# A change to a kernel

A Trainium2 kernel in Tile. Each change is traced through the code before it is run; then its result is given, and at the end why.

## The inputs

The reference program's inputs, by name, type and shape:

~~~text
x: float32 [4, 64, 256, 256]
L0_conv_c1_w: float32 [64, 64, 3, 3]
L0_conv_c1_b: float32 [64]
L0_conv_c2_w: float32 [128, 64]
L0_conv_c2_b: float32 [128]
L0_conv_sh_w: float32 [64, 1, 1, 3]
L0_conv_sh_b: float32 [64]
L0_conv_sv_w: float32 [64, 1, 3, 1]
L0_conv_sv_b: float32 [64]
L0_conv_gate_w: float32 [3, 64]
L0_conv_e0_w1: float32 [2, 64]
L0_conv_e0_b1: float32 [2]
L0_conv_e0_w2: float32 [2, 64]
L0_conv_e0_b2: float32 [2]
L0_conv_e0_w3: float32 [64, 2]
L0_conv_e0_b3: float32 [64]
L0_conv_e1_w1: float32 [4, 64]
L0_conv_e1_b1: float32 [4]
L0_conv_e1_w2: float32 [4, 64]
L0_conv_e1_b2: float32 [4]
L0_conv_e1_w3: float32 [64, 4]
L0_conv_e1_b3: float32 [64]
L0_conv_e2_w1: float32 [8, 64]
L0_conv_e2_b1: float32 [8]
L0_conv_e2_w2: float32 [8, 64]
L0_conv_e2_b2: float32 [8]
L0_conv_e2_w3: float32 [64, 8]
L0_conv_e2_b3: float32 [64]
L0_conv_proj_w: float32 [64, 64]
L0_conv_proj_b: float32 [64]
L1_conv_w1: float32 [64, 64, 3, 3]
L1_conv_b1: float32 [64]
L1_conv_gamma1: float32 [64]
L1_conv_beta1: float32 [64]
L1_conv_w2: float32 [64, 64, 3, 3]
L1_conv_b2: float32 [64]
L1_conv_gamma2: float32 [64]
L1_conv_beta2: float32 [64]
~~~

## The kernel

This version passes the check below.

~~~python
from collections import defaultdict
from contextlib import ExitStack
from itertools import zip_longest
import concourse.bass as bass
import concourse.tile as tile
from concourse import bass_isa, mybir
from concourse._compat import with_exitstack
F32 = mybir.dt.float32
F32R = mybir.dt.float32r
AF = mybir.ActivationFunctionType
ALU = mybir.AluOpType
AX = mybir.AxisListType
PSUM = bass.MemoryType.PSUM
DRAM = bass.MemoryType.DRAM
B, C, H, W = 4, 64, 256, 256
P = 128
NPAIR = H // 2
NSKEW = NPAIR + 1
PW = W + 2
GP = 2
GF = GP * W
NG = NPAIR // GP
NOCT = NG // 2
CG = 4
CPAIR = CG * GP
NCH = NG // CG
LOWS = (2, 4, 8)
NLOW = sum(LOWS)
GN_EPS = 1e-5
BN_EPS = 1e-5
KEEP = 14
QMAX = 127.0
ROUND = 12582912.0
@with_exitstack
def conv_preact_kernel(ctx: ExitStack, tc: tile.TileContext, io, col128, colset, col64):
    nc = tc.nc
    x_s = io["x"].rearrange("b c (two r) w -> b (c two) (r w)", two=2)
    out_v = io["out"].rearrange("b c (r two) w -> b two c r w", two=2)
    const = ctx.enter_context(tc.tile_pool(name="const", bufs=1))
    stat = ctx.enter_context(tc.tile_pool(name="stat", bufs=2))
    ring = ctx.enter_context(tc.tile_pool(name="ring", bufs=3))
    psum = ctx.enter_context(tc.tile_pool(name="psum", bufs=1, space=PSUM))
    dram = ctx.enter_context(tc.tile_pool(name="dram", bufs=1, space=DRAM))
    BANKS = {"c": 2, "a": 2, "p": 2, "k": 2}
    def bank(tag, name):
        return psum.tile([P, GP, W], F32, tag=tag, name=name, bufs=BANKS[tag])
    t1_d = [dram.tile([P, NPAIR, W], F32, name=f"t1_d{b}") for b in range(B)]
    y_d = [dram.tile([P, NPAIR, W], F32, name=f"y_d{b}") for b in range(B)]
    y_v = [t.rearrange("(par c) (q half) w -> half par c q w", par=2, half=2) for t in y_d]
    h1_d = [dram.tile([P, NSKEW, W], F32, name=f"h1_d{b}") for b in range(B)]
    h2_d = [dram.tile([P, NPAIR, W], F32, name=f"h2_d{b}") for b in range(B)]
    def flat(t):
        return t.rearrange("p a b -> p (a b)")
    def chunk_in(name):
        return ring.tile([P, CPAIR + 3, PW], F32, tag="in", name=name)
    def dense_in(name, n):
        return flat(chunk_in(name))[:, 0 : n * W].rearrange("p (a b) -> p a b", b=W)
    layers = ExitStack()
    def split_tiles(pool, name):
        tiles = [
            [pool.tile([P, CPAIR + 1, PW], F32R, name=f"half_{name}{i}{j}", bufs=1) for j in range(2)]
            for i in range(2)
        ]
        for t in (*tiles[0], *tiles[1]):
            nc.gpsimd.memset(t.bitcast(F32)[:, :, 0 : PW : PW - 1], 0.0)
        return tiles
    halves = split_tiles(layers.enter_context(tc.tile_pool(name="halves1", bufs=1)), "1")
    work = layers.enter_context(tc.tile_pool(name="work", bufs=2))
    def chunk_out(name, tag, bufs):
        return work.tile([P, CPAIR, W], F32, tag=tag, name=name, bufs=bufs)
    low = work.tile([P, NG // 4, GF], F32, name="low", bufs=1)
    plan = defaultdict(list)
    def at(step, order, call, *args):
        plan[step, order].append((call, args))
    eps = const.tile([P, 1], F32, name="eps")
    nc.vector.memset(eps, GN_EPS)
    eps_bn = const.tile([P, 1], F32, name="eps_bn")
    nc.vector.memset(eps_bn, BN_EPS)
    ones = const.tile([P, P], F32, name="ones")
    nc.vector.memset(ones, 1.0)
    zeros = const.tile([P, PW], F32, name="zeros")
    nc.vector.memset(zeros, 0.0)
    m128 = const.tile([P, io["m128"].shape[1]], F32, name="m128")
    def c128(name):
        return m128[:, col128[name][0] : col128[name][1]]
    def conv_weights(w):
        return w.rearrange("p (k m o) -> p k m o", k=3, m=2)
    def column(name, n=1):
        return const.tile([P, n], F32, name=name)
    av = const.tile([P, 3, C], F32, name="av")
    sv_sum, sh_sum, sh_bias, tap_bias = (column(n) for n in ("sv_sum", "sh_sum", "sh_bias", "tap_bias"))
    end, ends = column("end", 2), column("ends", 2)
    outer = const.tile([P, 2, W], F32, name="outer")
    wk = const.tile([P, 2, 2, 32], F32, name="wk")
    both = const.tile([P, P], F32, name="both")
    k_bias = column("k_bias")
    pw3 = const.tile([P, C], F32, name="pw3")
    pb3 = column("pb3", 3)
    wq = {n: const.tile([P, 6 * P], F32R, name=f"{n}_q") for n in ("w1", "w2")}
    w_scale = {n: column(f"scale_{n}") for n in ("w1", "w2")}
    sh = c128("sh")
    def weights():
        mset_t = chunk_out("mset", "o", 3)
        mset = flat(mset_t)[:, 0 : io["mset"].shape[1]]
        nc.sync.dma_start(mset, io["mset"])
        m64_t = chunk_out("m64", "o", 3)
        m64 = flat(m64_t)[0:C, 0 : io["m64"].shape[1]]
        nc.sync.dma_start(m64, io["m64"])
        def cset(name):
            return mset[:, colset[name][0] : colset[name][1]]
        def c64(name):
            return m64[:, col64[name][0] : col64[name][1]]
        nc.vector.tensor_tensor(flat(av), cset("c2_a"), cset("sv"), ALU.mult)
        nc.vector.tensor_reduce(sv_sum, c128("sv"), AX.X, ALU.add)
        nc.vector.tensor_reduce(sh_sum, sh, AX.X, ALU.add)
        nc.vector.tensor_scalar(sh_bias, sh_sum, c128("c2_ba"), c128("sh_b"), ALU.mult, ALU.add)
        nc.vector.tensor_scalar(tap_bias, sv_sum, sh_bias, c128("sv_b"), ALU.mult, ALU.add)
        for i in range(2):
            nc.vector.tensor_scalar(end[:, i : i + 1], sh[:, 2 * i : 2 * i + 1], c128("c2_ba"), None, ALU.mult)
        nc.vector.tensor_scalar(ends, end, sv_sum, None, ALU.mult)
        for i in range(2):
            o = outer[:, i, :]
            nc.vector.tensor_scalar(o, zeros[:, 0:W], sh_bias, None, ALU.add)
            nc.vector.tensor_tensor(o[:, 0 : W : W - 1], o[:, 0 : W : W - 1], end, ALU.subtract)
            nc.vector.tensor_scalar(o, o, c128("sv")[:, 2 * i : 2 * i + 1], None, ALU.mult)
        nc.vector.memset(wk, 0.0)
        ps = bank("k", "ps_wk")
        nc.tensor.matmul(ps[:, 0, 0:NLOW], c64("c2_k"), c64("w2_t")[:, 0:NLOW], start=True, stop=True)
        for s in range(2):
            half = slice(s * C, s * C + C)
            for i in range(2):
                o = 16 * (i ^ s)
                nc.vector.tensor_copy(wk[half, s, i, o : o + NLOW], ps[half, 0, 0:NLOW])
        nc.vector.memset(both, 0.0)
        ps = bank("p", "ps_kb")
        nc.tensor.matmul(ps[:, 0, 0:1], c64("w2_t"), c64("c2_bk"), start=True, stop=True)
        nc.vector.tensor_tensor(k_bias, ps[:, 0, 0:1], c128("e_b2"), ALU.add)
        ps = bank("k", "ps_pw3")
        nc.tensor.matmul(ps[:, 0, 0:C], c64("w3"), c64("proj_t")[:, 0:C], start=True, stop=True)
        nc.vector.tensor_copy(pw3, ps[:, 0, 0:C])
        ps = bank("p", "ps_pb3")
        nc.tensor.matmul(ps[:, 0, 0:3], c64("proj_t"), c64("b3"), start=True, stop=True)
        nc.vector.tensor_copy(pb3, ps[:, 0, 0:3])
        for name in ("w1", "w2"):
            w = cset(name)
            top = stat.tile([P, 1], F32, tag="s1", name=f"top_{name}")
            nc.vector.tensor_reduce(top, w, AX.X, ALU.max, apply_absolute_value=True)
            top_all = stat.tile([P, 1], F32, tag="s2", name=f"top_all_{name}")
            nc.gpsimd.partition_all_reduce(top_all, top, P, bass_isa.ReduceOp.max)
            scale = w_scale[name]
            nc.vector.tensor_scalar(scale, top_all, 1.0 / QMAX, None, ALU.mult)
            inv = stat.tile([P, 1], F32, tag="s3", name=f"inv_{name}")
            nc.vector.reciprocal(inv, scale)
            nc.vector.tensor_scalar(w, w, inv, ROUND, ALU.mult, ALU.add)
            nc.vector.tensor_scalar(w, w, ROUND, None, ALU.subtract)
            nc.vector.tensor_scalar(wq[name], w, QMAX, -QMAX, ALU.min, ALU.max)
    def combine(mv, n, avg, eps_t, out, name):
        mean = out[:, 0:1]
        ps = bank("k", f"ps_m_{name}")
        nc.tensor.matmul(ps[:, 0, 0:n], avg, mv[:, :, 0], start=True, stop=True)
        nc.vector.tensor_reduce(mean, ps[:, 0, 0:n], AX.X, ALU.add)
        nc.vector.tensor_scalar(mean, mean, 1.0 / n, None, ALU.mult)
        d = stat.tile([P, n], F32, tag="cd", name=f"d_{name}")
        nc.vector.tensor_scalar(d, mv[:, :, 0], mean, None, ALU.subtract)
        nc.vector.tensor_tensor(d, d, d, ALU.mult)
        nc.vector.tensor_tensor(d, d, mv[:, :, 1], ALU.add)
        yield
        ps = bank("p", f"ps_v_{name}")
        nc.tensor.matmul(ps[:, 0, 0:n], avg, d, start=True, stop=True)
        var = stat.tile([P, 1], F32, tag="cv", name=f"var_{name}")
        nc.vector.tensor_reduce(var, ps[:, 0, 0:n], AX.X, ALU.add)
        nc.scalar.activation(var, var, AF.Sqrt, bias=eps_t, scale=1.0 / n)
        nc.vector.reciprocal(out[:, 1:2], var)
    def group_norm(st, avg, out, name):
        mv = stat.tile([P, 1, 2], F32, tag="mv", name=f"mv_{name}")
        nc.vector.bn_aggr(mv[:, 0, :], flat(st))
        yield
        yield from combine(mv, 1, avg, eps, out, name)
    def convolve(ps, w, tiles, i, n, matrices=(0, 1)):
        w = conv_weights(w)
        terms = [(kx, m, t) for m in matrices for kx in range(3) for t in tiles]
        for j, (kx, m, t) in enumerate(terms):
            nc.tensor.matmul(
                ps[:, 0:n, :],
                w[:, kx, m, :],
                t[:, i + m : i + m + n, kx : kx + W],
                start=(j == 0),
                stop=(j == len(terms) - 1),
            )
    def prepare(halves, y, k, a=0, e=CPAIR + 1, do=("upper", "lower")):
        upper, lower = (t[:, a:e, 1 : 1 + W] for t in halves[k % 2])
        if "upper" in do:
            nc.scalar.activation(upper, y[:, a:e, :], AF.Copy)
        if "lower" in do:
            nc.vector.tensor_tensor(lower, y[:, a:e, :], upper.bitcast(F32), ALU.subtract)
    gn1, gn2, c1s, c1_bias = {}, {}, {}, {}
    bn1 = const.tile([P, B, 2], F32, name="bn1")
    bn2 = const.tile([P, B, 2], F32, name="bn2")
    st_x, x_in = {}, {}
    def stats_load(b, k, tag, bufs):
        x_in[b, k] = chunk_out(f"xs_in_{b}_{k}", tag, bufs)
        nc.sync.dma_start(flat(x_in[b, k]), x_s[b][:, k * CPAIR * W : (k + 1) * CPAIR * W])
    def stats_group(b, g):
        if g == 0:
            st_x[b] = stat.tile([P, NG, 6], F32, tag="st_x", name=f"st_x{b}")
        t = x_in[b, g // CG]
        i = g % CG * GP
        nc.vector.bn_stats(st_x[b][:, g, :], t[:, i : i + GP, :])
    def stats_end(b):
        own = stat.tile([P, 2], F32, tag="gx", name=f"gx_{b}")
        yield from group_norm(st_x.pop(b), c128("avgx"), own, f"x{b}")
        yield
        gn1[b] = stat.tile([P, 2], F32, tag="gn1", name=f"gn1_{b}")
        ps = bank("k", f"ps_gx_{b}")
        nc.tensor.matmul(ps[:, 0, 0:2], c128("from_x"), own, start=True, stop=True)
        nc.vector.tensor_copy(gn1[b], ps[:, 0, 0:2])
        c1s[b] = stat.tile([P, 3, 3, C], F32, tag="c1s", name=f"c1s_{b}")
        nc.vector.tensor_scalar(
            c1s[b].rearrange("p a b c -> p (a b c)"), c128("c1"), gn1[b][:, 1:2], None, ALU.mult
        )
        for half in (slice(0, C), slice(C, P)):
            nc.vector.tensor_reduce(both[half, half], c1s[b][half].rearrange("p a b c -> p c (a b)"), AX.X, ALU.add)
        yield
        ps = bank("p", f"ps_cb_{b}")
        nc.tensor.matmul(ps[:, 0, 0:1], both, gn1[b][:, 0:1], start=True, stop=True)
        c1_bias[b] = stat.tile([P, 1], F32, tag="c1b", name=f"c1b_{b}")
        nc.vector.tensor_tensor(c1_bias[b], c128("c1_b"), ps[:, 0, 0:1], ALU.subtract)
    xs_of, hs, xss, k_sb, pooled, open_c, open_a = {}, {}, {}, {}, {}, {}, {}
    finished = mybir.DependencyInfo(mybir.DependencyClass.Sync, mybir.DependencyReason.DATA)
    tick = column("tick")
    last, ticked = [], []
    def divide():
        ins = nc.gpsimd.memset(tick, 0.0)
        tc.add_manual_dep(ins.ins, last[0].ins.name, finished, reason="bank change")
        ticked[:] = [ins]
    def quarter(ps, out_half, in_half, w, rhs, at_out, **flags):
        o, i = (slice(h * C, h * C + C) for h in (out_half, in_half))
        ins = nc.tensor.matmul(ps[o, at_out[0] : at_out[1], :], w[i], rhs[i], **flags)
        if ticked:
            tc.add_manual_dep(ins.ins, ticked.pop().ins.name, finished, reason="bank change")
        last[:] = [ins]
    def rounds(*lists):
        for calls in zip_longest(*lists):
            for call in calls:
                if call:
                    quarter(*call[0], **call[1])
    def front_alloc(b, k):
        xs_of[b, k] = chunk_in(f"x_{b}_{k}")
    def front_load(b, k):
        x = xs_of[b, k]
        for half, slot, first, n in ((0, 2, 0, CG + 1), (0, 3, 1, CG), (1, 0, -1, CG + 1), (1, 3, 2, CG)):
            row = 2 * k * CPAIR + first
            if row < 0:
                row, slot, n = row + 4, slot + 2, n - 1
            n = min(n, (H - 1 - row) // 4 + 1)
            nc.sync.dma_start(
                x[half * C : half * C + C, slot : slot + 2 * n - 1 : 2, 1 : 1 + W],
                io["x"][b][:, row : row + 4 * n - 3 : 4, :],
            )
    def front_pad(b, k):
        x, mean = xs_of[b, k], gn1[b][:, 0:1]
        edges = zeros[:, 0 : 2 * CPAIR + 6].rearrange("p (a b) -> p a b", b=2)
        nc.gpsimd.tensor_scalar(x[:, :, 0 : PW : PW - 1], edges, mean, None, ALU.add)
        if k == 0:
            nc.gpsimd.tensor_scalar(x[C:P, 0, :], zeros[C:P], mean[C:P], None, ALU.add)
        if k == NCH - 1:
            nc.gpsimd.tensor_scalar(x[0:C, CPAIR + 2, :], zeros[0:C], mean[0:C], None, ALU.add)
    def conv_tile(b, n, t, in_half, first, last):
        ps, x = open_c[n, t], xs_of[b, n // 2]
        i = 4 * (n % 2) + 2
        terms = {
            (0, 0): ([(1, i), (2, i + 1)], [(0, i), (1, i + 1)]),
            (0, 1): ([(0, i - 2)], [(2, i + 1)]),
            (1, 0): ([(0, i + 1)], [(2, i + 2)]),
            (1, 1): ([(1, i + 1), (2, i)], [(0, i + 1), (1, i)]),
        }[t, in_half]
        lists = []
        for out_half in range(2):
            calls = [(ky, kx, slot) for ky, slot in terms[out_half] for kx in range(3)]
            lists.append(
                [
                    (
                        (ps, out_half, in_half, c1s[b][:, ky, kx, :], x[:, slot : slot + 3 : 2, kx : kx + W], (0, GP)),
                        dict(start=(first and i == 0), stop=(last and i == len(calls) - 1)),
                    )
                    for i, (ky, kx, slot) in enumerate(calls)
                ]
            )
        return lists
    def front_conv_a(b, n):
        if n == 0:
            pooled[b] = stat.tile([P, NG], F32, tag="pooled", name=f"pooled_{b}")
        for t in range(2):
            open_c[n, t] = bank("c", f"ps_c_{b}_{n}_{t}")
        rounds(*conv_tile(b, n, 0, 0, True, False), *conv_tile(b, n, 1, 1, True, False))
    def front_conv_b(b, n):
        rounds(*conv_tile(b, n, 1, 0, False, True), *conv_tile(b, n, 0, 1, False, True))
        for t in range(2):
            h = hs[b, n, t] = work.tile([P, GP, W], F32, tag=f"h{t}", name=f"h_{b}_{n}_{t}", bufs=5)
            nc.scalar.activation(flat(h), flat(open_c.pop((n, t))), AF.Gelu, bias=c1_bias[b])
    def taps_lists(b, n, slot, in_half, first, last):
        ps = open_a[n, slot]
        own = [(hs[b, n, t], (0, GP), 0) for t in range(2)]
        above = [(hs[b, n - 1, 1], (0, 1), 1)] if n > 0 else []
        above += [(hs[b, n, 1], (1, 2), 0)]
        below = [(hs[b, n, 0], (0, 1), 1)]
        below += [(hs[b, n + 1, 0], (1, 2), 0)] if n < NOCT - 1 else []
        terms = {
            (0, 0): ([(1, [own[0]])], [(1, [own[1]])]),
            (0, 1): ([(2, [own[0]]), (0, above)], [(0, [own[0]]), (2, [own[1]])]),
            (1, 0): ([(0, [own[1]]), (2, below)], [(0, [own[0]]), (2, [own[1]])]),
            (1, 1): ([(1, [own[1]])], [(1, [own[0]])]),
        }[slot, in_half]
        lists = []
        for out_half in range(2):
            calls = [(tap, *piece) for tap, pieces in terms[out_half] for piece in pieces]
            lists.append(
                [
                    (
                        (ps, out_half, in_half, av[:, tap, :], h[:, q : q + to[1] - to[0], :], to),
                        dict(start=(first and i == 0), stop=(last and i == len(calls) - 1)),
                    )
                    for i, (tap, h, to, q) in enumerate(calls)
                ]
            )
        return lists
    def front_taps_a(b, n):
        for slot in range(2):
            open_a[n, slot] = bank("a", f"ps_a_{b}_{n}_{slot}")
        rounds(*taps_lists(b, n, 1, 0, True, False), *taps_lists(b, n, 0, 1, True, False))
    def front_taps_b(b, n):
        rounds(*taps_lists(b, n, 0, 0, False, True), *taps_lists(b, n, 1, 1, False, True))
        for slot in range(2):
            ps = open_a.pop((n, slot))
            t = work.tile([P, GP, W], F32, tag="t", name=f"t_{b}_{n}_{slot}")
            nc.scalar.activation(flat(t), flat(ps), AF.Identity, bias=tap_bias, scale=sh[:, 1:2])
            nc.vector.scalar_tensor_tensor(
                t[:, :, 1:W], ps[:, :, 0 : W - 1], sh[:, 0:1], t[:, :, 1:W], ALU.mult, ALU.add
            )
            nc.vector.scalar_tensor_tensor(
                t[:, :, 0 : W - 1], ps[:, :, 1:W], sh[:, 2:3], t[:, :, 0 : W - 1], ALU.mult, ALU.add
            )
            nc.vector.tensor_tensor(
                t[:, :, 0 : W : W - 1],
                t[:, :, 0 : W : W - 1],
                ends.unsqueeze(1).to_broadcast([P, GP, 2]),
                ALU.subtract,
            )
            if (n, slot) in ((0, 0), (NOCT - 1, 1)):
                edge = t[0:C, slot, :]
                nc.vector.tensor_tensor(edge, edge, outer[0:C, slot, :], ALU.subtract)
            g = 2 * n + slot
            xss[b, g] = work.tile([P, GF], F32, tag="xs", name=f"xs_{b}_{g}", bufs=6)
            nc.scalar.activation(xss[b, g], flat(t), AF.Gelu, accum_out=pooled[b][:, g : g + 1])
    def front_k(b, j):
        ps = bank("k", f"ps_k_{b}_{j}")
        for t in range(2):
            for q in range(4):
                nc.tensor.matmul(
                    flat(ps)[32 * q : 32 * q + 32],
                    wk[:, q % 2, t, :],
                    flat(hs[b, 2 * j + q // 2, t]),
                    start=(t == 0),
                    stop=(t == 1),
                )
        k_sb[b, j] = work.tile([P, GF], F32, tag="k", name=f"k_{b}_{j}")
        nc.scalar.activation(k_sb[b, j], flat(ps), AF.Identity, bias=k_bias)
    def front_proj(b, n):
        pss = [bank("p", f"ps_p_{b}_{n}_{slot}") for slot in range(2)]
        proj = c128("proj")
        rounds(
            *(
                [((pss[i], i ^ s, i, proj, xss[b, 2 * n + s].rearrange("p (a b) -> p a b", b=W), (0, GP)), dict(start=True, stop=True))]
                for i in range(2)
                for s in range(2)
            )
        )
        k, i = n // 2, 4 * (n % 2) + 2
        for slot in range(2):
            t1 = xs_of[b, k][:, i + slot : i + slot + 3 : 2, 1 : 1 + W]
            nc.vector.tensor_tensor(t1, pss[slot], t1, ALU.add)
        if n % 2 == 1:
            nc.sync.dma_start(t1_d[b][:, k * CPAIR : (k + 1) * CPAIR, :], xs_of[b, k][:, 2 : CPAIR + 2, 1 : 1 + W])
    def front_q(b, j):
        ps = bank("k", f"ps_q_{b}_{j}")
        for q in range(4):
            nc.tensor.matmul(
                flat(ps)[32 * q : 32 * q + 32], c128("e_w1"), xss.pop((b, 4 * j + q)), start=True, stop=True
            )
        nc.vector.scalar_tensor_tensor(low[:, j, :], flat(ps), c128("e_b1"), k_sb.pop((b, j)), ALU.add, ALU.mult)
    wm, out_bias, ys, st_y = {}, {}, {}, {}
    def gate(b):
        psum_t = stat.tile([P, 1], F32, tag="s1", name=f"psum_{b}")
        nc.vector.tensor_reduce(psum_t, pooled.pop(b), AX.X, ALU.add)
        spread = stat.tile([P, P], F32, tag="spread", name=f"spread_{b}", bufs=1)
        nc.vector.tensor_scalar(spread, ones, psum_t, 1.0 / (H * W), ALU.mult, ALU.mult)
        yield
        ps = bank("k", f"ps_g_{b}")
        nc.tensor.matmul(ps[:, 0, 0:3], spread, c128("gate"), start=True, stop=True)
        lg = stat.tile([P, 3], F32, tag="lg", name=f"lg_{b}")
        nc.vector.tensor_copy(lg, ps[:, 0, 0:3])
        mx = stat.tile([P, 1], F32, tag="s2", name=f"mx_{b}")
        nc.vector.tensor_reduce(mx, lg, AX.X, ALU.max)
        nc.vector.tensor_scalar(lg, lg, mx, None, ALU.subtract)
        g = stat.tile([P, 3], F32, tag="gate", name=f"gate_{b}")
        nc.scalar.activation(g, lg, AF.Exp)
        tot = stat.tile([P, 1], F32, tag="s3", name=f"tot_{b}")
        nc.vector.tensor_reduce(tot, g, AX.X, ALU.add)
        nc.vector.reciprocal(tot, tot)
        nc.vector.tensor_scalar(g, g, tot, None, ALU.mult)
        keep = stat.tile([P, 3], F32, tag="keep", name=f"keep_{b}")
        beat = stat.tile([P, 2], F32, tag="beat", name=f"beat_{b}")
        for e in range(3):
            for n, o in enumerate(j for j in range(3) if j != e):
                nc.vector.tensor_tensor(
                    beat[:, n : n + 1], g[:, o : o + 1], g[:, e : e + 1], ALU.is_ge if o < e else ALU.is_gt
                )
            nc.vector.tensor_tensor(keep[:, e : e + 1], beat[:, 0:1], beat[:, 1:2], ALU.mult)
        nc.vector.tensor_scalar(keep, keep, -1.0, 1.0, ALU.mult, ALU.add)
        nc.vector.tensor_tensor(g, g, keep, ALU.mult)
        wm[b] = stat.tile([P, 4, C], F32, tag="wm", name=f"wm_{b}")
        for i in range(4):
            pick = stat.tile([P, 3], F32, tag="pick", name=f"pick_{b}_{i}")
            nc.vector.tensor_tensor(pick, g, c128(f"of_{i}"), ALU.mult)
            row = stat.tile([P, 1], F32, tag="row", name=f"row_{b}_{i}")
            nc.vector.tensor_reduce(row, pick, AX.X, ALU.add)
            nc.vector.tensor_scalar(wm[b][:, i, :], pw3, row, None, ALU.mult)
        pick = stat.tile([P, 3], F32, tag="pick", name=f"pick_{b}_b")
        nc.vector.tensor_tensor(pick, g, pb3, ALU.mult)
        out_bias[b] = stat.tile([P, 1], F32, tag="ob", name=f"ob_{b}")
        nc.vector.tensor_reduce(out_bias[b], pick, AX.X, ALU.add)
        nc.vector.tensor_tensor(out_bias[b], out_bias[b], c128("proj_b"), ALU.add)
    def out_load(b, k):
        ys[b, k] = chunk_out(f"y_{b}_{k}", "o", 3)
        nc.sync.dma_start(ys[b, k], t1_d[b][:, k * CPAIR : (k + 1) * CPAIR, :])
    def out_groups(b, j):
        if j == 0:
            st_y[b] = stat.tile([P, NG, 6], F32, tag="st_y", name=f"st_y{b}")
        k, slot = j // 2, j % 2
        pss = []
        for i in range(2):
            ps = bank("p", f"ps_o_{b}_{j}_{i}")
            rows = slice(i * C, i * C + C)
            w = wm[b][rows, 2 * slot : 2 * slot + 2, :]
            nc.tensor.matmul(flat(ps), flat(w), low[rows, k, :], start=True, stop=True)
            pss.append(ps)
        for i, ps in enumerate(pss):
            g = 2 * j + i
            y = ys[b, k][:, 4 * i + slot : 4 * i + slot + 3 : 2, :]
            nc.vector.scalar_tensor_tensor(y, ps, out_bias[b], y, ALU.add, ALU.add)
            nc.vector.bn_stats(st_y[b][:, g, :], y)
            if g % CG == CG - 1:
                y = ys.pop((b, k))
                for half in range(2):
                    for slot in range(2):
                        nc.sync.dma_start(
                            y_v[b][half, slot ^ half][:, k * CG : (k + 1) * CG],
                            y[half * C : half * C + C, slot : CPAIR - 1 + slot : 2],
                        )
    def out_end(b):
        gn2[b] = const.tile([P, 3], F32, name=f"gn2_{b}")
        yield from group_norm(st_y.pop(b), c128("avg4"), gn2[b][:, 0:2], f"y{b}")
        nc.vector.tensor_scalar(gn2[b][:, 2:3], gn2[b][:, 0:1], gn2[b][:, 1:2], -1.0, ALU.mult, ALU.mult)
    y_in, h_out, st_h = {}, {}, {}
    def conv1_load(b, k):
        y = y_in[b, k] = dense_in(f"yn_{b}_{k}", CPAIR + 1)
        a = 1 if k == 0 else 0
        nc.sync.dma_start(y[:, a : CPAIR + 1, :], y_d[b][:, k * CPAIR + a - 1 : (k + 1) * CPAIR, :])
    def conv1_prepare(b, k):
        y = y_in[b, k]
        a = 1 if k == 0 else 0
        if k == 0:
            nc.gpsimd.memset(y[:, 0, :], 0.0)
        nc.scalar.activation(y[:, a:, :], y[:, a:, :], AF.Identity, bias=gn2[b][:, 2:3], scale=gn2[b][:, 1:2])
        prepare(halves, y, k, do=("upper",))
    def conv1_lower(b, k):
        prepare(halves, y_in.pop((b, k)), k, do=("lower",))
    def conv1(b, s):
        if s == 0:
            st_h[b] = stat.tile([P, NG + 1, 6], F32, tag="st_h", name=f"st_h{b}")
        k, i = s // CG, s % CG * GP
        st = st_h[b]
        ps = bank("ca"[s % 2], f"ps_h_{b}_{s}")
        if s < NG:
            if i == 0:
                h_out[b] = chunk_out(f"h1_{b}_{k}", "s", 2)
            h = h_out[b][:, i : i + GP, :]
            convolve(ps, wq["w1"], halves[k % 2], i, GP)
            nc.scalar.activation(h, ps, AF.Identity, bias=c128("b1"), scale=w_scale["w1"])
            if s == 0:
                nc.vector.bn_stats(st[0:C, NG, :], h[0:C, 0, :])
                nc.vector.bn_stats(st[:, 0, :], h[:, 1, :])
            else:
                nc.vector.bn_stats(st[:, s, :], h)
            if s % CG == CG - 1:
                nc.scalar.dma_start(h1_d[b][:, k * CPAIR : (k + 1) * CPAIR, :], h_out.pop(b))
        else:
            h = stat.tile([P, 1, W], F32, tag="h_end", name=f"h_end_{b}")
            convolve(ps, wq["w1"], halves[(NCH - 1) % 2], CPAIR, 1, (0,))
            nc.scalar.activation(h, ps[:, 0:1, :], AF.Identity, bias=c128("b1"), scale=w_scale["w1"])
            nc.vector.bn_stats(st[C:P, NG, :], h[C:P, 0, :])
            nc.scalar.dma_start(h1_d[b][:, NPAIR:NSKEW, :], h)
            nc.vector.bn_aggr(bn1[:, b, :], flat(st_h.pop(b)))
    for k in range(NCH):
        stats_load(0, k, *(("s", 2), ("o", 3))[k % 2])
        if k == 0:
            nc.sync.dma_start(m128, io["m128"])
        for g in range(k * CG, (k + 1) * CG):
            stats_group(0, g)
    for k in range(2):
        front_alloc(0, k)
        front_load(0, k)
    weights()
    for _ in stats_end(0):
        pass
    for k in range(2):
        front_pad(0, k)
    def at_each(places, chain):
        for place in places:
            at(*place, next, chain, None)
    F_STEPS = NOCT
    CONV1 = B * F_STEPS
    def plan_front(b):
        t = b * F_STEPS
        for k in range(NCH):
            if b > 0 or k >= 2:
                at(t + 2 * k - 1, 0, front_alloc, b, k)
                at(t + 2 * k - 1, 0, front_pad, b, k)
                at(t + 2 * k - 1, 0, front_load, b, k)
        for n in range(NOCT):
            at(t + n, 2, front_conv_a, b, n)
            at(t + n, 3, divide)
            at(t + n, 5, front_conv_b, b, n)
            at(t + n + 2, 6, front_taps_a, b, n)
            at(t + n + 2, 7, divide)
            at(t + n + 2, 9, front_taps_b, b, n)
            at(t + n + 3, 4, front_proj, b, n)
        for j in range(NG // 4):
            at(t + 2 * j + 3, 4, front_k, b, j)
            at(t + 2 * j + 4, 8, front_q, b, j)
        at_each(((t + NOCT + 2, 5), (t + NOCT + 2, 8)), gate(b))
    def plan_stats(b, t, per):
        for k in range(NCH):
            at(t + int((k - 1) * CG / per), 11, stats_load, b, k, "s", 2)
        for g in range(NG):
            at(t + int(g / per), 10, stats_group, b, g)
        e = t + int(NG / per) + 1
        at_each(((e, 10), (e + 1, 4), (e + 1, 8), (e + 2, 4), (e + 2, 8)), stats_end(b))
    def plan_out(b, t, per, order):
        for k in range(NCH):
            at(max(t + int((k - 1.5) * 2 / per) - 1, t - 2), 5, out_load, b, k)
        for j in range(NG // 2):
            at(t + int(j / per), order, out_groups, b, j)
        e = t + int(NG / 2 / per) + 1
        at_each(((e, 10), (e + 1, 4), (e + 1, 8)), out_end(b))
    def plan_conv1(b):
        t = CONV1 + b * (NG + 1)
        for k in range(NCH):
            at(CONV1 - 1 + 2 * k if b == 0 and k < 3 else t + 4 * k - 9, 0, conv1_load, b, k)
            at(t + (-1, 2)[k] if b == 0 and k < 2 else t + 4 * k - 4, 1, conv1_prepare, b, k)
            at(t + (-1, 2)[k] if b == 0 and k < 2 else t + 4 * k - 4, 10, conv1_lower, b, k)
        for s in range(NG + 1):
            at(t + s, 2, conv1, b, s)
    for b in range(B):
        plan_front(b)
        if b < B - 1:
            plan_stats(b + 1, b * F_STEPS + 1, 2.5)
        plan_out(b, (b + 1) * F_STEPS + 3, 1 if b < B - 1 else 0.25, 7)
        plan_conv1(b)
    with tc.manual_schedule(
        engines={mybir.EngineType.PE, mybir.EngineType.SP, mybir.EngineType.DVE, mybir.EngineType.Pool}
    ):
        for key in sorted(plan):
            for call, args in plan[key]:
                call(*args)
    def bn_affine(mv, gamma, beta, out, name):
        ms = stat.tile([P, 2], F32, tag="ms", name=f"ms_{name}")
        for _ in combine(mv, B, c128("avg2"), eps_bn, ms, name):
            pass
        nc.vector.tensor_tensor(out[:, 0:1], ms[:, 1:2], c128(gamma), ALU.mult)
        t = stat.tile([P, 1], F32, tag="s1", name=f"t_{name}")
        nc.vector.tensor_tensor(t, ms[:, 0:1], out[:, 0:1], ALU.mult)
        nc.vector.tensor_tensor(out[:, 1:2], c128(beta), t, ALU.subtract)
    h_in = {}
    chunks = [(b, k) for b in range(B) for k in range(NCH)]
    def conv2_load(i):
        b, k = chunks[i]
        h = h_in[i] = dense_in(f"h_{b}_{k}", CPAIR + 1)
        nc.sync.dma_start(h, h1_d[b][:, k * CPAIR : (k + 1) * CPAIR + 1, :])
    def conv2_prepare(i):
        b, k = chunks[i]
        h = h_in.pop(i)
        cuts = (0, GP + 1, CPAIR + 1) if i == 0 else (0, CPAIR + 1)
        for a, e in zip(cuts, cuts[1:]):
            nc.scalar.activation(h[:, a:e, :], h[:, a:e, :], AF.Relu, bias=ss1[:, 1:2], scale=ss1[:, 0:1])
            if k == 0 and a == 0:
                nc.gpsimd.memset(h[C:P, 0, :], 0.0)
            if k == NCH - 1:
                nc.gpsimd.memset(h[0:C, CPAIR, :], 0.0)
            prepare(halves2, h, k, a, e)
    for i in range(2):
        conv2_load(i)
    ss1 = const.tile([P, 2], F32, name="ss1")
    bn_affine(bn1, "g1", "be1", ss1, "bn1")
    layers.close()
    kept = ctx.enter_context(tc.tile_pool(name="kept", bufs=1, reuse_waits="tile"))
    halves_pool = ExitStack()
    halves2 = split_tiles(
        halves_pool.enter_context(tc.tile_pool(name="halves2", bufs=1, reuse_waits="tile")), "2"
    )
    conv2_prepare(0)
    h2 = {}
    def chunk_h2(b, k):
        h2[b, k] = kept.tile([P, CPAIR, W], F32, tag="h2", name=f"h2_{b}_{k}", bufs=KEEP)
        return h2[b, k]
    for i, (b, k) in enumerate(chunks):
        if k == 0:
            st = stat.tile([P, NG, 6], F32, tag="st_h", name=f"st_h2_{b}")
        h = chunk_h2(b, k)
        for n in range(CG):
            if n == 0 and i + 2 < len(chunks):
                conv2_load(i + 2)
            if n == 0 and i + 1 < len(chunks):
                conv2_prepare(i + 1)
            ps = bank("ca"[n % 2], f"ps_h2_{b}_{k}_{n}")
            convolve(ps, wq["w2"], halves2[k % 2], n * GP, GP)
            o = h[:, n * GP : (n + 1) * GP, :]
            nc.scalar.activation(o, ps, AF.Identity, bias=c128("b2"), scale=w_scale["w2"])
            nc.vector.bn_stats(st[:, k * CG + n, :], o)
        if i < len(chunks) - KEEP:
            nc.scalar.dma_start(h2_d[b][:, k * CPAIR : (k + 1) * CPAIR, :], h)
            del h2[b, k]
        if k == NCH - 1:
            nc.vector.bn_aggr(bn2[:, b, :], flat(st))
    steps = chunks[-KEEP:] + chunks[:-KEEP]
    shift = const.tile([P, B], F32, name="shift")
    ss2 = const.tile([P, 2], F32, name="ss2")
    y_of = {}
    halves_pool.close()
    end = ctx.enter_context(tc.tile_pool(name="end", bufs=2, reuse_waits="tile"))
    AHEAD = 4
    def end_load(i):
        b, k = steps[i]
        if i % 5 < 3:
            y_of[i] = dense_in(f"y_end_{b}_{k}", CPAIR)
        else:
            y_of[i] = end.tile([P, CPAIR, W], F32, tag="y", name=f"y_end_{b}_{k}")
        nc.sync.dma_start(y_of[i], y_d[b][:, k * CPAIR : (k + 1) * CPAIR, :])
    for i in range(AHEAD):
        end_load(i)
    bn_affine(bn2, "g2", "be2", ss2, "bn2")
    for b in range(B):
        nc.vector.tensor_scalar(shift[:, b : b + 1], gn2[b][:, 2:3], ss2[:, 1:2], None, ALU.add)
    for i, (b, k) in enumerate(steps):
        if i + AHEAD < len(steps):
            end_load(i + AHEAD)
        y, h = y_of.pop(i), h2.pop((b, k))
        v = end.tile([P, CPAIR, W], F32, tag="v", name=f"v_{b}_{k}")
        nc.scalar.activation(v, y, AF.Identity, bias=shift[:, b : b + 1], scale=gn2[b][:, 1:2])
        nc.vector.scalar_tensor_tensor(h, h, ss2[:, 0:1], v, ALU.mult, ALU.add)
        nc.vector.scalar_tensor_tensor(h, h, 0.0, y, ALU.max, ALU.add)
        for par in range(2):
            nc.sync.dma_start(out_v[b, par][:, k * CPAIR : (k + 1) * CPAIR, :], h[par * C : (par + 1) * C])
        j = i - 3 + KEEP
        if i >= 3 and j < len(steps):
            b2, k2 = steps[j]
            nc.sync.dma_start(chunk_h2(b2, k2), h2_d[b2][:, k2 * CPAIR : (k2 + 1) * CPAIR, :])
def _packed(parts, rows):
    import numpy as np
    at, cols, n = {}, [], 0
    for name, a in parts.items():
        a = np.asarray(a).reshape(rows, -1)
        at[name] = (n, n + a.shape[1])
        cols.append(a)
        n += a.shape[1]
    return np.ascontiguousarray(np.concatenate(cols, axis=1)), at
def _layout(a):
    import numpy as np
    f = np.float32
    def pair(t, taps):
        z = np.zeros_like(t[..., 0, :])
        return np.concatenate(
            [np.stack([z if k is None else t[..., k, :] for k in outs], -2) for outs in taps]
        )
    N = None
    TO_SKEWED = (((N, 0), (0, 1)), ((1, 2), (2, N)))
    TO_ALIGNED = (((1, 0), (0, N)), ((N, 2), (2, 1)))
    def conv(w, how):
        t = w.transpose(1, 3, 2, 0)
        return np.stack([pair(t, taps) for taps in how], 2)
    def twice(v):
        return np.concatenate([v, v])
    def diagonal(m):
        z = np.zeros_like(m)
        return np.concatenate([np.concatenate([m, z], 1), np.concatenate([z, m], 1)])
    def rank_rows(v):
        v = np.concatenate([v, np.zeros((16 - NLOW, v.shape[1]), f)])
        return np.tile(v, (8, 1))
    e = [{k: np.asarray(a[f"L0_conv_e{i}_{k}"]) for k in ("w1", "b1", "w2", "b2", "w3", "b3")} for i in range(3)]
    l0 = {k[8:]: np.asarray(v) for k, v in a.items() if k.startswith("L0_conv_")}
    l1 = {k[8:]: np.asarray(v) for k, v in a.items() if k.startswith("L1_conv_")}
    w1, w2 = (np.concatenate([x[k] for x in e]) for k in ("w1", "w2"))
    w3 = np.concatenate([x["w3"] for x in e], axis=1)
    low_b1, low_b2 = (np.concatenate([x[k] for x in e])[:, None] for k in ("b1", "b2"))
    sv = l0["sv_w"].reshape(C, 3)
    c2_a = l0["c2_w"][:C].T
    expert = np.repeat(np.arange(3), LOWS)
    of = np.zeros((4, 2, 2, 2, 16, 3), f)
    for i, (group, half) in enumerate(((0, 0), (1, 0), (1, 1), (0, 1))):
        of[i, :, group, half, np.arange(NLOW), expert] = 1.0
    chan = np.arange(P) % C
    m128 = {
        "c1": twice(l0["c1_w"].transpose(1, 2, 3, 0)),
        "e_w1": diagonal(np.concatenate([w1.T, np.zeros((C, 16 - NLOW), f)], 1)),
        "proj": twice(l0["proj_w"].T),
        "avg4": (chan[:, None] // 2 == chan[None] // 2).astype(f) / 4,
        "avg2": (chan[:, None] == chan[None]).astype(f) / 2,
        "avgx": (np.arange(P)[:, None] // 4 == np.arange(P)[None] // 4).astype(f) / 4,
        "from_x": (np.arange(P)[:, None] == 2 * chan[None]).astype(f),
        "gate": twice(l0["gate_w"].T),
        **{f"of_{i}": of[i] for i in range(4)},
        "sh": twice(l0["sh_w"].reshape(C, 3)),
        "sv": twice(sv),
        "e_b1": rank_rows(low_b1), "e_b2": rank_rows(low_b2),
        "c1_b": twice(l0["c1_b"]), "c2_ba": twice(l0["c2_b"][:C]), "sh_b": twice(l0["sh_b"]),
        "sv_b": twice(l0["sv_b"]), "proj_b": twice(l0["proj_b"]),
        "b1": twice(l1["b1"]), "g1": twice(l1["gamma1"]), "be1": twice(l1["beta1"]),
        "b2": twice(l1["b2"]), "g2": twice(l1["gamma2"]), "be2": twice(l1["beta2"]),
    }
    mset = {
        "w1": conv(l1["w1"], TO_SKEWED), "w2": conv(l1["w2"], TO_ALIGNED),
        "c2_a": twice(np.stack([c2_a] * 3, 1)), "sv": twice(np.stack([sv.T] * C)),
    }
    m64 = {
        "c2_k": np.tile(l0["c2_w"][C:], (1, 2)),
        "c2_bk": l0["c2_b"][C:],
        "w2_t": rank_rows(w2).T,
        "w3": rank_rows(w3.T).T,
        "proj_t": np.tile(l0["proj_w"].T, (1, 2)),
        "b3": np.stack([x["b3"] for x in e], 1),
    }
    return _packed(m128, P), _packed(mset, P), _packed(m64, C)
def kernel(**inputs):
    import numpy as _np
    import concourse.bacc as _bacc
    from concourse.bass_utils import run_bass_kernel_spmd as _run
    (m128, col128), (mset, colset), (m64, col64) = _layout(inputs)
    arrays = {"x": _np.ascontiguousarray(inputs["x"]), "m128": m128, "mset": mset, "m64": m64}
    nc = _bacc.Bacc("TRN2", target_bir_lowering=False, num_devices=1, dynamic_dma_scratch_size=1024)
    io = {n: nc.dram_tensor(f"in_{n}", a.shape, F32, kind="ExternalInput").ap() for n, a in arrays.items()}
    io["out"] = nc.dram_tensor("out_0", (B, C, H, W), F32, kind="ExternalOutput").ap()
    with tile.TileContext(nc) as tc:
        conv_preact_kernel(tc, io, col128, colset, col64)
    r = _run(nc, [{f"in_{n}": a for n, a in arrays.items()}], core_ids=[0])
    return r.results[0]["out_0"]
~~~

## The check

Each version is built for the chip and then run in the instruction-level simulator with its race detector on. The run must end, and the outputs must be finite and agree with the reference within bounds. A version can fail by a data race, a semaphore race, a deadlock, NaN or inf, wrong values, a read of memory that it has not written, or a refusal by the build. The simulator fills memory that was never written with NaN and refuses most reads of bytes that still belong to an earlier tile. Tile gives a tile its slot at its first write; tiles of one tag take their slots in the order in which the code first writes them, while other ready work may be reordered; a deadlock over slots is found when the kernel is built. The race detector takes semaphore waits and drains, with what follows from them, as order. Queue order serves between TensorE's matmuls and transposes, except in the row-tile case below; on another engine it does not order a compute instruction's write after an earlier compute instruction's read, whatever the distance. It also counts as data races, when nothing orders them, two engines on one PSUM bank and 32-partition quadrant, reads included; two matmuls from different row tiles of one tiling mode into one bank and quadrant; and two Pool instructions in which different Q7 cores both read or both write the same 16 partitions, the cores being counted from each operand's start partition. A wait on an engine's compute instruction covers its earlier compute instructions. Most reads of SBUF or PSUM bytes last written under another tensor's name are refused, padding included.

## Change 1, to the kernel above

~~~diff
--- before.py
+++ after.py
@@ -57,14 +57,14 @@
         return flat(chunk_in(name))[:, 0 : n * W].rearrange("p (a b) -> p a b", b=W)
     layers = ExitStack()
     def split_tiles(pool, name):
-        tiles = [
-            [pool.tile([P, CPAIR + 1, PW], F32R, name=f"half_{name}{i}{j}", bufs=1) for j in range(2)]
-            for i in range(2)
-        ]
-        for t in (*tiles[0], *tiles[1]):
+        tiles = []
+        for i in range(2):
+            t = pool.tile([P, 2 * (CPAIR + 1), PW], F32R, tag="half", name=f"half_{name}{i}", bufs=2)
             nc.gpsimd.memset(t.bitcast(F32)[:, :, 0 : PW : PW - 1], 0.0)
+            tiles.append([t[:, j * (CPAIR + 1) : (j + 1) * (CPAIR + 1), :] for j in range(2)])
         return tiles
-    halves = split_tiles(layers.enter_context(tc.tile_pool(name="halves1", bufs=1)), "1")
+    halves1_pool = layers.enter_context(tc.tile_pool(name="halves1", bufs=1))
+    halves = []
     work = layers.enter_context(tc.tile_pool(name="work", bufs=2))
     def chunk_out(name, tag, bufs):
         return work.tile([P, CPAIR, W], F32, tag=tag, name=name, bufs=bufs)
@@ -235,17 +235,21 @@
         ticked[:] = [ins]
     def quarter(ps, out_half, in_half, w, rhs, at_out, **flags):
         o, i = (slice(h * C, h * C + C) for h in (out_half, in_half))
-        ins = nc.tensor.matmul(ps[o, at_out[0] : at_out[1], :], w[i], rhs[i], **flags)
-        if ticked:
-            tc.add_manual_dep(ins.ins, ticked.pop().ins.name, finished, reason="bank change")
-        last[:] = [ins]
-    def rounds(*lists):
+        last[:] = [nc.tensor.matmul(ps[o, at_out[0] : at_out[1], :], w[i], rhs[i], **flags)]
+    def rounds(*lists, divided=False):
         for calls in zip_longest(*lists):
             for call in calls:
                 if call:
                     quarter(*call[0], **call[1])
+                    if divided and ticked:
+                        tc.add_manual_dep(last[0].ins, ticked.pop().ins.name, finished, reason="bank change")
     def front_alloc(b, k):
-        xs_of[b, k] = chunk_in(f"x_{b}_{k}")
+        c = b * NCH + k
+        if c % 5 < 3 or c >= B * NCH - 3:
+            xs_of[b, k] = chunk_in(f"x_{b}_{k}")
+        else:
+            t = halves1_pool.tile([P, 2 * (CPAIR + 1), PW], F32, tag="half", name=f"x_{b}_{k}", bufs=2)
+            xs_of[b, k] = t[:, 0 : CPAIR + 3, :]
     def front_load(b, k):
         x = xs_of[b, k]
         for half, slot, first, n in ((0, 2, 0, CG + 1), (0, 3, 1, CG), (1, 0, -1, CG + 1), (1, 3, 2, CG)):
@@ -294,7 +298,7 @@
             open_c[n, t] = bank("c", f"ps_c_{b}_{n}_{t}")
         rounds(*conv_tile(b, n, 0, 0, True, False), *conv_tile(b, n, 1, 1, True, False))
     def front_conv_b(b, n):
-        rounds(*conv_tile(b, n, 1, 0, False, True), *conv_tile(b, n, 0, 1, False, True))
+        rounds(*conv_tile(b, n, 1, 0, False, True), *conv_tile(b, n, 0, 1, False, True), divided=True)
         for t in range(2):
             h = hs[b, n, t] = work.tile([P, GP, W], F32, tag=f"h{t}", name=f"h_{b}_{n}_{t}", bufs=5)
             nc.scalar.activation(flat(h), flat(open_c.pop((n, t))), AF.Gelu, bias=c1_bias[b])
@@ -329,7 +333,7 @@
             open_a[n, slot] = bank("a", f"ps_a_{b}_{n}_{slot}")
         rounds(*taps_lists(b, n, 1, 0, True, False), *taps_lists(b, n, 0, 1, True, False))
     def front_taps_b(b, n):
-        rounds(*taps_lists(b, n, 0, 0, False, True), *taps_lists(b, n, 1, 1, False, True))
+        rounds(*taps_lists(b, n, 0, 0, False, True), *taps_lists(b, n, 1, 1, False, True), divided=True)
         for slot in range(2):
             ps = open_a.pop((n, slot))
             t = work.tile([P, GP, W], F32, tag="t", name=f"t_{b}_{n}_{slot}")
@@ -397,6 +401,7 @@
         yield
         ps = bank("k", f"ps_g_{b}")
         nc.tensor.matmul(ps[:, 0, 0:3], spread, c128("gate"), start=True, stop=True)
+        yield
         lg = stat.tile([P, 3], F32, tag="lg", name=f"lg_{b}")
         nc.vector.tensor_copy(lg, ps[:, 0, 0:3])
         mx = stat.tile([P, 1], F32, tag="s2", name=f"mx_{b}")
@@ -404,6 +409,7 @@
         nc.vector.tensor_scalar(lg, lg, mx, None, ALU.subtract)
         g = stat.tile([P, 3], F32, tag="gate", name=f"gate_{b}")
         nc.scalar.activation(g, lg, AF.Exp)
+        yield
         tot = stat.tile([P, 1], F32, tag="s3", name=f"tot_{b}")
         nc.vector.tensor_reduce(tot, g, AX.X, ALU.add)
         nc.vector.reciprocal(tot, tot)
@@ -463,24 +469,35 @@
         nc.vector.tensor_scalar(gn2[b][:, 2:3], gn2[b][:, 0:1], gn2[b][:, 1:2], -1.0, ALU.mult, ALU.mult)
     y_in, h_out, st_h = {}, {}, {}
     def conv1_load(b, k):
-        y = y_in[b, k] = dense_in(f"yn_{b}_{k}", CPAIR + 1)
+        if b == 0 and k == 0:
+            y = y_in[b, k] = chunk_out(f"yn_{b}_{k}", "s", 2)
+        else:
+            y = y_in[b, k] = dense_in(f"yn_{b}_{k}", CPAIR + 1)
         a = 1 if k == 0 else 0
-        nc.sync.dma_start(y[:, a : CPAIR + 1, :], y_d[b][:, k * CPAIR + a - 1 : (k + 1) * CPAIR, :])
+        at_y = y[:, y.shape[1] - CPAIR - 1 + a :, :]
+        nc.sync.dma_start(at_y, y_d[b][:, k * CPAIR + a - 1 : (k + 1) * CPAIR, :])
     def conv1_prepare(b, k):
         y = y_in[b, k]
         a = 1 if k == 0 else 0
+        at_y = y[:, y.shape[1] - CPAIR - 1 + a :, :]
+        nc.scalar.activation(at_y, at_y, AF.Identity, bias=gn2[b][:, 2:3], scale=gn2[b][:, 1:2])
+        upper, lower = (t[:, :, 1 : 1 + W] for t in halves[k % 2])
         if k == 0:
-            nc.gpsimd.memset(y[:, 0, :], 0.0)
-        nc.scalar.activation(y[:, a:, :], y[:, a:, :], AF.Identity, bias=gn2[b][:, 2:3], scale=gn2[b][:, 1:2])
-        prepare(halves, y, k, do=("upper",))
+            for t in (upper, lower):
+                nc.gpsimd.memset(t.bitcast(F32)[:, 0, :], 0.0)
+        nc.scalar.activation(upper[:, a:, :], at_y, AF.Copy)
     def conv1_lower(b, k):
-        prepare(halves, y_in.pop((b, k)), k, do=("lower",))
+        y = y_in.pop((b, k))
+        a = 1 if k == 0 else 0
+        at_y = y[:, y.shape[1] - CPAIR - 1 + a :, :]
+        upper, lower = (t[:, a:, 1 : 1 + W] for t in halves[k % 2])
+        nc.vector.tensor_tensor(lower, at_y, upper.bitcast(F32), ALU.subtract)
     def conv1(b, s):
         if s == 0:
             st_h[b] = stat.tile([P, NG + 1, 6], F32, tag="st_h", name=f"st_h{b}")
         k, i = s // CG, s % CG * GP
         st = st_h[b]
-        ps = bank("ca"[s % 2], f"ps_h_{b}_{s}")
+        ps = bank("c" if b == 0 and s < 10 else "ca"[s % 2], f"ps_h_{b}_{s}")
         if s < NG:
             if i == 0:
                 h_out[b] = chunk_out(f"h1_{b}_{k}", "s", 2)
@@ -520,25 +537,28 @@
             at(*place, next, chain, None)
     F_STEPS = NOCT
     CONV1 = B * F_STEPS
+    def tail(step):
+        return step if step < CONV1 else CONV1 + 4 * (step - CONV1)
     def plan_front(b):
         t = b * F_STEPS
         for k in range(NCH):
             if b > 0 or k >= 2:
-                at(t + 2 * k - 1, 0, front_alloc, b, k)
-                at(t + 2 * k - 1, 0, front_pad, b, k)
-                at(t + 2 * k - 1, 0, front_load, b, k)
+                early = 1 if (b, k) == (B - 1, NCH - 1) else 2
+                for call in (front_alloc, front_pad, front_load):
+                    at(t + 2 * k - early, 0, call, b, k)
         for n in range(NOCT):
             at(t + n, 2, front_conv_a, b, n)
-            at(t + n, 3, divide)
-            at(t + n, 5, front_conv_b, b, n)
-            at(t + n + 2, 6, front_taps_a, b, n)
-            at(t + n + 2, 7, divide)
-            at(t + n + 2, 9, front_taps_b, b, n)
-            at(t + n + 3, 4, front_proj, b, n)
+            place = t + n + 2 if b < B - 1 else tail(t + n + 2)
+            at(place, 3, front_taps_a, b, n)
+            at(place, 4, divide)
+            at(t + n, 6, front_conv_b, b, n)
+            at(place, 7, front_taps_b, b, n)
+            at(t + n + 3 if b < B - 1 else tail(t + n + 3), 5, front_proj, b, n)
         for j in range(NG // 4):
-            at(t + 2 * j + 3, 4, front_k, b, j)
-            at(t + 2 * j + 4, 8, front_q, b, j)
-        at_each(((t + NOCT + 2, 5), (t + NOCT + 2, 8)), gate(b))
+            at(t + 2 * j + 3 if b < B - 1 else tail(t + 2 * j + 3), 9, front_k, b, j)
+            at(t + 2 * j + 4 if b < B - 1 else tail(t + 2 * j + 4), 9, front_q, b, j)
+        e = t + NOCT + 2 if b < B - 1 else tail(t + NOCT + 2)
+        at_each(((e, 1), (e, 5), (e, 10), (e, 12)), gate(b))
     def plan_stats(b, t, per):
         for k in range(NCH):
             at(t + int((k - 1) * CG / per), 11, stats_load, b, k, "s", 2)
@@ -555,17 +575,24 @@
         at_each(((e, 10), (e + 1, 4), (e + 1, 8)), out_end(b))
     def plan_conv1(b):
         t = CONV1 + b * (NG + 1)
+        if b == 0:
+            at(t - 3, 0, lambda: halves.extend(split_tiles(halves1_pool, "1")))
         for k in range(NCH):
-            at(CONV1 - 1 + 2 * k if b == 0 and k < 3 else t + 4 * k - 9, 0, conv1_load, b, k)
-            at(t + (-1, 2)[k] if b == 0 and k < 2 else t + 4 * k - 4, 1, conv1_prepare, b, k)
-            at(t + (-1, 2)[k] if b == 0 and k < 2 else t + 4 * k - 4, 10, conv1_lower, b, k)
+            if b == 0 and k < 3:
+                load, ready = ((t - 3, t - 1), (t - 1, t + 1), (t + 2, t + 5))[k]
+            else:
+                load, ready = t + 4 * k - 9, t + 4 * k - 4
+            at(load, 0, conv1_load, b, k)
+            at(ready, 1, conv1_prepare, b, k)
+            at(ready, 10, conv1_lower, b, k)
         for s in range(NG + 1):
             at(t + s, 2, conv1, b, s)
     for b in range(B):
         plan_front(b)
         if b < B - 1:
             plan_stats(b + 1, b * F_STEPS + 1, 2.5)
-        plan_out(b, (b + 1) * F_STEPS + 3, 1 if b < B - 1 else 0.25, 7)
+        last_one = b == B - 1
+        plan_out(b, CONV1 + 12 if last_one else (b + 1) * F_STEPS + 3, 0.25 if last_one else 1, 8)
         plan_conv1(b)
     with tc.manual_schedule(
         engines={mybir.EngineType.PE, mybir.EngineType.SP, mybir.EngineType.DVE, mybir.EngineType.Pool}
~~~

### Trace

Step 1. Hunks in order.
- `split_tiles`: four F32R tiles become two of 18 rows under tag "half", bufs=2. `halves` starts as an empty list.
- `quarter`/`rounds`: the dependency on the tick moves into `rounds` and applies only with `divided=True`.
- `front_alloc`: chunks with c%5 in {3,4} and c<61 use the "half" slots.
- `front_conv_b`, `front_taps_b`: pass `divided=True`.
- `gate`: two more yields.
- `conv1_load`/`conv1_prepare`/`conv1_lower`: row arithmetic through `at_y`; chunk (0,0) goes into tag "s"; row 0 of the halves is memset on Pool.
- `conv1`: bank "c" only for b==0, s<10.
- `plan_front`: new orders; earlier loads; one `divide` per taps place; `tail` stretches the last steps.
- `plan_conv1`, `plan_out`: new times.

Step 2. Space. The old halves took 4×9×258×4 = 37152 bytes per partition. The new take 2×18×258×4 = 37152. No growth.

Step 3. Row arithmetic in conv1. Chunk (0,0) has `y.shape[1]` = 8 and a=1, so `at_y` starts at 8-8-1+1 = 0: eight rows, against `y_d` rows 0..8, also eight. A nine-row chunk starts at a. For k=0, b>0, row 0 of y is left unwritten, and `at_y` starts at 1, so nothing reads it. Row 0 of upper and lower is written by `nc.gpsimd.memset(t.bitcast(F32)[:, 0, :], 0.0)`, and the pad columns by the memset in `split_tiles` over all 18 rows. Each byte that the matmuls read is written under the half's own name.

Step 4. Slots. NCH=16, B*NCH=64. A chunk c is first written at step 2c-2 (63 at 125), and its last access is the SP store at step 2c+4, order 5.
- Half: chunk 8 at step 14 takes a slot that chunk 3 left at 10. The last, 58 and 59, end at 120 and 122; `split_tiles` writes at 125.
- Ring: 5 at step 8, when 0 ended at 4. Chunk 63 at 125 takes 60's, ended at 124.
- y1 at 127 takes 61's (126). y2 at 130 takes 62's (128).
- y3 is loaded at 131 while chunk 63 lives until tail(130)=136. Could SP block itself? y1 ends with `conv1_lower` at 129, so a third slot is free. y4 at 135 finds y2's, ended at 133.

With slots drawn from whatever is free, there is no cycle.

Step 5. Other lifetimes. `front_pad(b,0)` at t-2 reads gn1, set by the fourth `next` of `stats_end` at step t-3, order 4. xs has 6 buffers: by step 2j+4, order 7, g=4j..4j+5 are live, six in all, and `front_q` pops four at order 9. h: tile n is last used at n+3, and bufs=5 suffices. `gate` now has three yields and four places, the last (e,12) with e=t+34; `out_groups` starts at t+35, or at 140 against 136 for the last batch. `low[:,0]` is read at t+35 and t+36 order 8, rewritten at t+36 order 9.

Step 6. The divides. The question: does every change of row tile within a bank still have one? `conv_a` opens bank 0 with in_half 0 (weight and data partitions 0-63) and bank 1 with in_half 1 (partitions 64-127). `conv_b` does the reverse: `conv_tile(b, n, 1, 0, False, True)` puts row tile 0 into bank 1, and `conv_tile(b, n, 0, 1, ...)` puts row tile 1 into bank 0. Both output halves are written in each, so the quadrants coincide.

The Trainium skill's PSUM page says that different row tiles may not access one PSUM bank at the same time and that software must keep them apart. Queue order does not serve there. The order comes from Pool's `tick` memset, which waits for `last[0]`, and the first `conv_b` matmul that waits for it.

Step 7. A middle trip, b=1, n=10, step 42: conv_a at order 2, taps_a(1,8) at 3, `divide` at 4 with `last` the final taps_a matmul. Proj at 5 runs undivided and leaves `ticked` alone; each of its banks sees one row tile only. conv_b at 6 pops the tick at its first matmul. The wait covers conv_a and taps_a, and taps_b at 7 stands behind the same wait on PE. Ordered.

Step 8. Last trips. conv(3,31) is at step 127, and taps(3,29) has place 127, so a divide is there. Steps 128 and 132 have taps only, each with its divide; taps_b pops it.

At batch borders, step t (b>0) holds taps(b-1,30), whose place is t-32+32 = t; step t+1 holds taps(b-1,31). Those are covered as well.

Step 9. First trips. b=0: `place = t + n + 2` is 2 for n=0, and `at(place, 4, divide)` is the only planned divide; the line `at(t + n, 3, divide)` is removed. So steps 0 and 1 have conv_a(0,0), conv_b(0,0), conv_a(0,1), conv_b(0,1) and no divide.

`ticked` starts as `[]`, so `if divided and ticked` is false. In step 0 nothing of another engine stands between orders 2 and 6 that PE would wait for: no taps, no proj, no k or q.

The last conv_a matmul writes bank "c" of t=1, output half 1, from row tile 64; conv_b's first and second write the same bank from row tile 0. Both output halves are involved, so bank and quadrants meet.

Step 10. Could another order close it? Tile gives no semaphore between two TensorE instructions that write one tile. The evacuation by Gelu comes after conv_b. The waits for x loads and `c1s` concern SP and DVE, not the earlier matmuls. Step 1 repeats the same with the other trip. Nothing closes it.

Step 11. Weighing. The build should go through: operands are legal, and no slot cycle was found. The unordered pair of row tiles occurs at the very first convolution, on every schedule, since PE order is fixed. The forecast is a data race in PSUM in `front_conv_a`/`front_conv_b` at (0,0), before the tail is reached.

Verdict before the run: it fails with a data race (chance of passing: 4 in 100).

### Result

The version failed with a data race.

~~~text
PsumBankConflict: PSUM bank conflict (core 0): PE WRITE(ps_c_0_0_1_320) and the earlier PE WRITE(ps_c_0_0_1_320) both use PSUM bank 5, partitions 0-31, and nothing orders them: the earlier instruction is PE instruction #31 and engine PE is only synchronized with PE instructions through #7. PSUM collision: two Tensor Engine matmuls from different row tiles (stationary operands at SBUF partitions 64 and 0, tiling mode 64x64) write the same PSUM bank quadrant (partitions 0-63 and 0-63) without ordering. The PE array runs different row tiles of one tiling mode concurrently; on trn2 this is NRT error 1004 (PSUM_COLLISION) at 4 or more fp32 columns per matmul and silently wrong sums at 1-2 columns.
Prior Instruction I-343 :  PE Matmult out=[dt.float32@ps_c_0_0_1_320_set:[[512, 64], [1, 512]]] in=[dt.float32@x_0_0_219_set+182150:[[2838, 64], [516, 2], [1, 256]], dt.float32@c1s_0_305_set+37376:[[576, 64], [1, 64]]] start_tensor_calc=False stop_tensor_calc=False tile_size=(64, 64) tile_position=(64, 0) 
Current Instruction I-345 :  PE Matmult out=[dt.float32@ps_c_0_0_1_320_set:[[512, 64], [1, 512]]] in=[dt.float32@x_0_0_219_set+774:[[2838, 64], [516, 2], [1, 256]], dt.float32@c1s_0_305_set:[[576, 64], [1, 64]]] start_tensor_calc=False stop_tensor_calc=False tile_size=(64, 64) tile_position=(0, 0) 
~~~

## Trying a fix

Step 9 found it: steps 0 and 1 plan no `divide`, so conv_b runs with `ticked` empty. I-343 is conv_a's matmul into `ps_c_0_0_1` from row tile (64, 0), I-345 is conv_b's from (0, 0), and PE is synchronized only through #7, before #31.

~~~diff
--- before.py
+++ after.py
@@ -552,4 +552,6 @@
             at(place, 3, front_taps_a, b, n)
             at(place, 4, divide)
+            if b == 0 and n < 2:
+                at(n, 4, divide)
             at(t + n, 6, front_conv_b, b, n)
             at(place, 7, front_taps_b, b, n)
~~~

Steps 0 and 1 each gain one tick between `front_conv_a` at order 2 and `front_conv_b` at order 6, whose first matmul pops it. Every other convolution step already has a taps divide, later batches included, so none is doubled. The two memsets reuse `tick` and take no space, and Pool waits only for PE work issued earlier, so no cycle arises. The remaining risk is a later fault in the stretched tail or the shared half slots that this early stop hid. Chance of passing: 80 in 100.

The patched version passed the check.

The run confirms the forecast: with a `divide` in steps 0 and 1 the whole check passes, tail and shared half slots included; the patched version was not run on a chip. The patch cures the fault, since `front_conv_b` now waits for real completion of `front_conv_a`. It gives up the overlap of the two at those steps. Steps 128 and 132 keep their own divide, so no other place needs mending.

## Why change 1 failed

Row tiles of one tiling mode may run at the same time, so PE queue order does not keep their writes to one PSUM bank and quadrant apart; a completion wait or an explicit drain must. The rule comes from the PSUM page that step 6 cites.

Before the change, `at(t + n, 3, divide)` followed each convolution's own index and gave every one such a wait, the first two included.

A run on a chip would be exposed to the collision: the PSUM page and the message both give error 1004 at 4 or more fp32 columns, and these matmuls write 512.

The trace in hindsight. The forecast was right. Step 9 decided it, and it holds. Step 10's answer that no other wait orders the pair is borne out for step 0 by the message. The same race in step 1 is likely, but no run had a divide in step 0 alone. Step 8's "taps only" is too strong: `conv1` and `front_proj`, among others, also run at steps 128 and 132, but neither changes row tile within a bank, so its divides still suffice. The slot and lifetime counts of steps 4 and 5 come out the same when recounted, and the patched version leaves those lines as they are.

To carry over. When barriers planned per step are merged and rescheduled by a lagging stage's index, list the first and last steps where only one stage runs, and check that each switch of row tile in one tiling mode within one PSUM bank and quadrant still has a completion wait or an explicit drain.
